# Rescheduling the interleaved side work: the spread of the second-layer sum, the first tile's row repeat and turn, and the tail of the last two tiles

A Trainium2 kernel in raw Bass, reviewed for correctness before it was run.

## The reference

~~~python
import numpy as np
import jax
import jax.numpy as jnp
def _softmax(x, axis=-1):
    return jax.nn.softmax(x, axis=axis)
def _gelu(x):
    return jax.nn.gelu(x, approximate=True)
def _silu(x):
    return jax.nn.silu(x)
def _sigmoid(x):
    return jax.nn.sigmoid(x)
def _layernorm(x, axis=-1, eps=1e-05):
    m = jnp.mean(x, axis=axis, keepdims=True)
    v = jnp.var(x, axis=axis, keepdims=True)
    return (x - m) / jnp.sqrt(v + eps)
def _scatter_add(tgt, idx, src, axis=0):
    return tgt.at[idx].add(src)
def _segment_sum(src, seg, n):
    return jax.ops.segment_sum(src, seg, n)
kernel_name = 'mk_dlrm_tower_d1_rec_r8_d3adf9'
def setup_inputs(seed: int=0):
    np.random.seed(seed)
    _w = jnp.asarray
    def _rec_inputs():
        import jax
        import jax.numpy as jnp
        _tk = jax.random.key(seed)
        dense_ctx = jax.random.normal(jax.random.fold_in(_tk, 190), (1024, 16), jnp.float32)
        ids = jnp.stack([jax.random.randint(jax.random.fold_in(_tk, 200 + f), (1024,), 0, v, jnp.int32) for f, v in enumerate([12500, 125000, 1250, 1000, 1250, 1250, 1000, 1000, 125000, 12500, 1250, 1250, 1000, 12500, 125000, 125000, 12500, 125000, 12500, 1250, 1250, 1250, 1000, 12500, 1000, 125000, 1250, 1250, 12500, 12500, 125000, 1250, 125000, 12500, 125000, 12500, 1000, 125000, 12500])], axis=1)
        tbl_0 = 0.05 * jax.random.normal(jax.random.fold_in(_tk, 500 + 0), (12500, 16), jnp.float32)
        tbl_1 = 0.05 * jax.random.normal(jax.random.fold_in(_tk, 500 + 1), (125000, 16), jnp.float32)
        tbl_2 = 0.05 * jax.random.normal(jax.random.fold_in(_tk, 500 + 2), (1250, 16), jnp.float32)
        tbl_3 = 0.05 * jax.random.normal(jax.random.fold_in(_tk, 500 + 3), (1000, 16), jnp.float32)
        tbl_4 = 0.05 * jax.random.normal(jax.random.fold_in(_tk, 500 + 4), (1250, 16), jnp.float32)
        tbl_5 = 0.05 * jax.random.normal(jax.random.fold_in(_tk, 500 + 5), (1250, 16), jnp.float32)
        tbl_6 = 0.05 * jax.random.normal(jax.random.fold_in(_tk, 500 + 6), (1000, 16), jnp.float32)
        tbl_7 = 0.05 * jax.random.normal(jax.random.fold_in(_tk, 500 + 7), (1000, 16), jnp.float32)
        tbl_8 = 0.05 * jax.random.normal(jax.random.fold_in(_tk, 500 + 8), (125000, 16), jnp.float32)
        tbl_9 = 0.05 * jax.random.normal(jax.random.fold_in(_tk, 500 + 9), (12500, 16), jnp.float32)
        tbl_10 = 0.05 * jax.random.normal(jax.random.fold_in(_tk, 500 + 10), (1250, 16), jnp.float32)
        tbl_11 = 0.05 * jax.random.normal(jax.random.fold_in(_tk, 500 + 11), (1250, 16), jnp.float32)
        tbl_12 = 0.05 * jax.random.normal(jax.random.fold_in(_tk, 500 + 12), (1000, 16), jnp.float32)
        tbl_13 = 0.05 * jax.random.normal(jax.random.fold_in(_tk, 500 + 13), (12500, 16), jnp.float32)
        tbl_14 = 0.05 * jax.random.normal(jax.random.fold_in(_tk, 500 + 14), (125000, 16), jnp.float32)
        tbl_15 = 0.05 * jax.random.normal(jax.random.fold_in(_tk, 500 + 15), (125000, 16), jnp.float32)
        tbl_16 = 0.05 * jax.random.normal(jax.random.fold_in(_tk, 500 + 16), (12500, 16), jnp.float32)
        tbl_17 = 0.05 * jax.random.normal(jax.random.fold_in(_tk, 500 + 17), (125000, 16), jnp.float32)
        tbl_18 = 0.05 * jax.random.normal(jax.random.fold_in(_tk, 500 + 18), (12500, 16), jnp.float32)
        tbl_19 = 0.05 * jax.random.normal(jax.random.fold_in(_tk, 500 + 19), (1250, 16), jnp.float32)
        tbl_20 = 0.05 * jax.random.normal(jax.random.fold_in(_tk, 500 + 20), (1250, 16), jnp.float32)
        tbl_21 = 0.05 * jax.random.normal(jax.random.fold_in(_tk, 500 + 21), (1250, 16), jnp.float32)
        tbl_22 = 0.05 * jax.random.normal(jax.random.fold_in(_tk, 500 + 22), (1000, 16), jnp.float32)
        tbl_23 = 0.05 * jax.random.normal(jax.random.fold_in(_tk, 500 + 23), (12500, 16), jnp.float32)
        tbl_24 = 0.05 * jax.random.normal(jax.random.fold_in(_tk, 500 + 24), (1000, 16), jnp.float32)
        tbl_25 = 0.05 * jax.random.normal(jax.random.fold_in(_tk, 500 + 25), (125000, 16), jnp.float32)
        tbl_26 = 0.05 * jax.random.normal(jax.random.fold_in(_tk, 500 + 26), (1250, 16), jnp.float32)
        tbl_27 = 0.05 * jax.random.normal(jax.random.fold_in(_tk, 500 + 27), (1250, 16), jnp.float32)
        tbl_28 = 0.05 * jax.random.normal(jax.random.fold_in(_tk, 500 + 28), (12500, 16), jnp.float32)
        tbl_29 = 0.05 * jax.random.normal(jax.random.fold_in(_tk, 500 + 29), (12500, 16), jnp.float32)
        tbl_30 = 0.05 * jax.random.normal(jax.random.fold_in(_tk, 500 + 30), (125000, 16), jnp.float32)
        tbl_31 = 0.05 * jax.random.normal(jax.random.fold_in(_tk, 500 + 31), (1250, 16), jnp.float32)
        tbl_32 = 0.05 * jax.random.normal(jax.random.fold_in(_tk, 500 + 32), (125000, 16), jnp.float32)
        tbl_33 = 0.05 * jax.random.normal(jax.random.fold_in(_tk, 500 + 33), (12500, 16), jnp.float32)
        tbl_34 = 0.05 * jax.random.normal(jax.random.fold_in(_tk, 500 + 34), (125000, 16), jnp.float32)
        tbl_35 = 0.05 * jax.random.normal(jax.random.fold_in(_tk, 500 + 35), (12500, 16), jnp.float32)
        tbl_36 = 0.05 * jax.random.normal(jax.random.fold_in(_tk, 500 + 36), (1000, 16), jnp.float32)
        tbl_37 = 0.05 * jax.random.normal(jax.random.fold_in(_tk, 500 + 37), (125000, 16), jnp.float32)
        tbl_38 = 0.05 * jax.random.normal(jax.random.fold_in(_tk, 500 + 38), (12500, 16), jnp.float32)
        _rk = jax.random.fold_in(_tk, 7)
        W_top1 = 0.0606339 * jax.random.normal(jax.random.fold_in(_tk, 801), (272, 512), jnp.float32)
        W_top2 = 0.0441942 * jax.random.normal(jax.random.fold_in(_tk, 802), (512, 256), jnp.float32)
        W_top3 = 0.0625 * jax.random.normal(jax.random.fold_in(_tk, 803), (256, 1), jnp.float32)
        b_top1 = jnp.zeros((512,), jnp.float32)
        b_top2 = jnp.zeros((256,), jnp.float32)
        return (dense_ctx, ids, tbl_0, tbl_1, tbl_2, tbl_3, tbl_4, tbl_5, tbl_6, tbl_7, tbl_8, tbl_9, tbl_10, tbl_11, tbl_12, tbl_13, tbl_14, tbl_15, tbl_16, tbl_17, tbl_18, tbl_19, tbl_20, tbl_21, tbl_22, tbl_23, tbl_24, tbl_25, tbl_26, tbl_27, tbl_28, tbl_29, tbl_30, tbl_31, tbl_32, tbl_33, tbl_34, tbl_35, tbl_36, tbl_37, tbl_38, W_top1, b_top1, W_top2, b_top2, W_top3)
    dense_ctx, ids, tbl_0, tbl_1, tbl_2, tbl_3, tbl_4, tbl_5, tbl_6, tbl_7, tbl_8, tbl_9, tbl_10, tbl_11, tbl_12, tbl_13, tbl_14, tbl_15, tbl_16, tbl_17, tbl_18, tbl_19, tbl_20, tbl_21, tbl_22, tbl_23, tbl_24, tbl_25, tbl_26, tbl_27, tbl_28, tbl_29, tbl_30, tbl_31, tbl_32, tbl_33, tbl_34, tbl_35, tbl_36, tbl_37, tbl_38, W_top1, b_top1, W_top2, b_top2, W_top3 = _rec_inputs()
    def _L0_rec_setup():
        import jax, jax.numpy as jnp
        import numpy as np
        B, M0, D = (256, 39, 16)
        CIN_SIZE = [128, 128]
        def _cin(inputs, weights):
            X0 = inputs
            Xi = inputs
            res = []
            for W in weights:
                mi = Xi.shape[1]
                z = jnp.einsum('bmd,bnd->bdmn', X0, Xi)
                z = z.reshape(z.shape[0], z.shape[1], M0 * mi)
                Xi = jnp.einsum('bdp,po->bod', z, W)
                res.append(Xi)
            res = jnp.concatenate(res, axis=1)
            return jnp.sum(res, axis=-1)
        key = jax.random.key(seed)
        k1, k2, k3 = jax.random.split(key, 3)
        inputs = jax.random.normal(k1, (B, M0, D), dtype=jnp.float32)
        W0 = jax.random.normal(k2, (M0 * M0, CIN_SIZE[0]), dtype=jnp.float32) * 0.05
        W1 = jax.random.normal(k3, (M0 * CIN_SIZE[0], CIN_SIZE[1]), dtype=jnp.float32) * 0.05
        return {'inputs': inputs, 'W0': W0, 'W1': W1}
    _L0_rec_all = _L0_rec_setup()
    _L0_rec_in = {k: v for k, v in _L0_rec_all.items() if k in ('W0', 'W1')}
    del _L0_rec_all
    return {'dense_ctx': dense_ctx, 'ids': ids, 'tbl_0': tbl_0, 'tbl_1': tbl_1, 'tbl_2': tbl_2, 'tbl_3': tbl_3, 'tbl_4': tbl_4, 'tbl_5': tbl_5, 'tbl_6': tbl_6, 'tbl_7': tbl_7, 'tbl_8': tbl_8, 'tbl_9': tbl_9, 'tbl_10': tbl_10, 'tbl_11': tbl_11, 'tbl_12': tbl_12, 'tbl_13': tbl_13, 'tbl_14': tbl_14, 'tbl_15': tbl_15, 'tbl_16': tbl_16, 'tbl_17': tbl_17, 'tbl_18': tbl_18, 'tbl_19': tbl_19, 'tbl_20': tbl_20, 'tbl_21': tbl_21, 'tbl_22': tbl_22, 'tbl_23': tbl_23, 'tbl_24': tbl_24, 'tbl_25': tbl_25, 'tbl_26': tbl_26, 'tbl_27': tbl_27, 'tbl_28': tbl_28, 'tbl_29': tbl_29, 'tbl_30': tbl_30, 'tbl_31': tbl_31, 'tbl_32': tbl_32, 'tbl_33': tbl_33, 'tbl_34': tbl_34, 'tbl_35': tbl_35, 'tbl_36': tbl_36, 'tbl_37': tbl_37, 'tbl_38': tbl_38, 'W_top1': W_top1, 'b_top1': b_top1, 'W_top2': W_top2, 'b_top2': b_top2, 'W_top3': W_top3, 'L0_rec_W0': _L0_rec_in['W0'], 'L0_rec_W1': _L0_rec_in['W1']}
def reference(dense_ctx, ids, tbl_0, tbl_1, tbl_2, tbl_3, tbl_4, tbl_5, tbl_6, tbl_7, tbl_8, tbl_9, tbl_10, tbl_11, tbl_12, tbl_13, tbl_14, tbl_15, tbl_16, tbl_17, tbl_18, tbl_19, tbl_20, tbl_21, tbl_22, tbl_23, tbl_24, tbl_25, tbl_26, tbl_27, tbl_28, tbl_29, tbl_30, tbl_31, tbl_32, tbl_33, tbl_34, tbl_35, tbl_36, tbl_37, tbl_38, W_top1, b_top1, W_top2, b_top2, W_top3, L0_rec_W0, L0_rec_W1):
    import jax
    import jax.numpy as jnp
    def _L0_rec_ref(inputs, W0, W1):
        import jax, jax.numpy as jnp
        import numpy as np
        B, M0, D = (256, 39, 16)
        CIN_SIZE = [128, 128]
        def _cin(inputs, weights):
            X0 = inputs
            Xi = inputs
            res = []
            for W in weights:
                mi = Xi.shape[1]
                z = jnp.einsum('bmd,bnd->bdmn', X0, Xi)
                z = z.reshape(z.shape[0], z.shape[1], M0 * mi)
                Xi = jnp.einsum('bdp,po->bod', z, W)
                res.append(Xi)
            res = jnp.concatenate(res, axis=1)
            return jnp.sum(res, axis=-1)
        return _cin(inputs, [W0, W1])
    e = jnp.stack([tbl_0[ids[:, 0]], tbl_1[ids[:, 1]], tbl_2[ids[:, 2]], tbl_3[ids[:, 3]], tbl_4[ids[:, 4]], tbl_5[ids[:, 5]], tbl_6[ids[:, 6]], tbl_7[ids[:, 7]], tbl_8[ids[:, 8]], tbl_9[ids[:, 9]], tbl_10[ids[:, 10]], tbl_11[ids[:, 11]], tbl_12[ids[:, 12]], tbl_13[ids[:, 13]], tbl_14[ids[:, 14]], tbl_15[ids[:, 15]], tbl_16[ids[:, 16]], tbl_17[ids[:, 17]], tbl_18[ids[:, 18]], tbl_19[ids[:, 19]], tbl_20[ids[:, 20]], tbl_21[ids[:, 21]], tbl_22[ids[:, 22]], tbl_23[ids[:, 23]], tbl_24[ids[:, 24]], tbl_25[ids[:, 25]], tbl_26[ids[:, 26]], tbl_27[ids[:, 27]], tbl_28[ids[:, 28]], tbl_29[ids[:, 29]], tbl_30[ids[:, 30]], tbl_31[ids[:, 31]], tbl_32[ids[:, 32]], tbl_33[ids[:, 33]], tbl_34[ids[:, 34]], tbl_35[ids[:, 35]], tbl_36[ids[:, 36]], tbl_37[ids[:, 37]], tbl_38[ids[:, 38]]], axis=1)
    z = _L0_rec_ref(e, L0_rec_W0, L0_rec_W1)
    z = z.reshape(z.shape[0], -1)
    h = jnp.concatenate([z, dense_ctx], axis=1)
    h = jnp.maximum(h @ W_top1 + b_top1, 0.0)
    h = jnp.maximum(h @ W_top2 + b_top2, 0.0)
    y = h @ W_top3
    return y
_drawn_inputs = setup_inputs
def setup_inputs(seed=0):
    import zlib
    import numpy as np
    out = dict(_drawn_inputs(seed))
    spreads = {'b_top1': (0.0, 0.1), 'b_top2': (0.0, 0.1)}
    factors = {'tbl_0': 4.712,
     'tbl_1': 5.207,
     'tbl_2': 5.066,
     'tbl_3': 4.874,
     'tbl_4': 5.196,
     'tbl_5': 5.279,
     'tbl_6': 4.806,
     'tbl_7': 5.016,
     'tbl_8': 5.053,
     'tbl_9': 4.888,
     'tbl_10': 5.094,
     'tbl_11': 4.835,
     'tbl_12': 4.853,
     'tbl_13': 4.452,
     'tbl_14': 4.94,
     'tbl_15': 5.047,
     'tbl_16': 5.196,
     'tbl_17': 5.011,
     'tbl_18': 5.234,
     'tbl_19': 5.466,
     'tbl_20': 5.028,
     'tbl_21': 4.985,
     'tbl_22': 4.766,
     'tbl_23': 4.891,
     'tbl_24': 4.906,
     'tbl_25': 4.864,
     'tbl_26': 5.044,
     'tbl_27': 5.024,
     'tbl_28': 4.844,
     'tbl_29': 4.995,
     'tbl_30': 5.049,
     'tbl_31': 4.489,
     'tbl_32': 4.917,
     'tbl_33': 5.208,
     'tbl_34': 4.932,
     'tbl_35': 5.17,
     'tbl_36': 4.866,
     'tbl_37': 5.147,
     'tbl_38': 5.235,
     'L0_rec_W1': 5.357}
    for name, (base, spread) in spreads.items():
        noise = np.random.default_rng([zlib.crc32(name.encode()), seed]).standard_normal(out[name].shape)
        drawn = base * np.exp(spread * noise) if base else spread * noise
        out[name] = jnp.asarray(drawn.astype(out[name].dtype))
    for name, factor in factors.items():
        out[name] = (out[name] * factor).astype(out[name].dtype)
    return out
~~~

## The kernel before

This version passed the check below.

~~~python
from contextlib import ExitStack
import numpy as np
import concourse.bass as bass
import concourse.mybir as mybir
FIELDS, DIM, BATCH, OUT = 39, 16, 1024, 128
TILE = 128
TILES, PAIRS = BATCH // TILE, BATCH // TILE // 2
CHUNKS = 4
COLS = TILE * DIM // CHUNKS
TURNS = (13, 0, 26)
SHIFTS = list(range(7))
STEPS = len(SHIFTS)
STACK = len(TURNS) * FIELDS
ROWS = [STACK if shift else 2 * FIELDS for shift in SHIFTS]
HEIGHT = STACK + max(SHIFTS) + 1
DS = 4
GROUP = 128 // DIM
GROUPS = 4
PART = 32
EXT = FIELDS + 1
CTX, H1, H2 = 16, 512, 256
Z_RING = 4
SUM_AT = {(1, 2): 2, (1, 3): 2, (1, 4): 2, (1, 5): 3, (1, 6): 4,
          (2, 0): 3, (2, 1): 2, (2, 2): 1, (2, 3): 2, (2, 4): 2, (2, 5): 2, (2, 6): 3,
          (3, 0): 3, (3, 1): 3, (3, 2): 2, (3, 3): 2, (3, 4): 1}
SUM_END = (3, 4)
H1_AT = [(3, 6), (0, 0), (0, 1), (0, 2)]
H2_AT = [(0, 4), (0, 5)]
Y_AT = (1, 0)
REPEAT_AT = (2, 5)
TURN_AT = [(2, 5), (2, 6)]
B_GROUPS = [1, 3]
BLOCK = 10
PER_BANK = 3
def is_small(rows):
    return rows % BLOCK == 0 and rows <= 128 * BLOCK
def build(nc, ctx_t, ids, small_ids, tables, w0_mn, w0_nm, w1, wt1, wt1_rest, wt2, bt2, wt3,
          ident, consts, out):
    f32, f32r, bf16, i32 = mybir.dt.float32, mybir.dt.float32r, mybir.dt.bfloat16, mybir.dt.int32
    ALU, ACT = mybir.AluOpType, mybir.ActivationFunctionType
    small = sum(is_small(table.shape[0]) for table in tables)
    banks = small // PER_BANK
    assert small == banks * PER_BANK
    with ExitStack() as ctx:
        def sbuf(name, shape, dt=f32):
            return ctx.enter_context(nc.sbuf_tensor(name, shape, dt))
        def sem(name):
            return ctx.enter_context(nc.semaphore(name))
        w0_sb = sbuf("w0_sb", [STACK, STEPS, OUT])
        w0_other = sbuf("w0_other", [STACK, STEPS, OUT])
        w0_hi = sbuf("w0_hi", [STACK, STEPS, OUT], f32r)
        w0_lo = sbuf("w0_lo", [STACK, STEPS, OUT], f32r)
        w1_sb = sbuf("w1_sb", [OUT, FIELDS, OUT])
        wt1_sb = sbuf("wt1_sb", [128, 2, H1])
        wt1_ctx = sbuf("wt1_ctx", [CTX + 1, H1])
        wt2_sb = sbuf("wt2_sb", [128, H1 // 128, H2])
        wt3_sb = sbuf("wt3_sb", [128, H2 // 128])
        bt2_sb = sbuf("bt2_sb", [128, H2 // 128])
        ident_sb = sbuf("ident_sb", [128, 128])
        consts_sb = sbuf("consts_sb", [128, GROUP + BLOCK + 1])
        mask_sb = consts_sb[:, 0:GROUP]
        numbers_sb = consts_sb[:, GROUP:GROUP + BLOCK]
        middle_sb = consts_sb[:, GROUP + BLOCK:]
        ids_sb = sbuf("ids_sb", [TILE, TILES, FIELDS], i32)
        ids_now = sbuf("ids_now", [TILE, 2, FIELDS], i32)
        rows_sb = sbuf("rows_sb", [TILE, 2, HEIGHT * DIM])
        gate_sb = sbuf("gate_sb", [1, 2])
        s_sb = sbuf("s_sb", [HEIGHT, 2, TILE, DIM])
        a_sb = sbuf("a_sb", [STACK, 2, COLS])
        z_sb = sbuf("z_sb", [STACK, Z_RING, COLS])
        z_hi = sbuf("z_hi", [STACK, Z_RING, COLS], f32r)
        z_lo = sbuf("z_lo", [STACK, Z_RING, COLS], f32r)
        x1t_sb = sbuf("x1t_sb", [OUT, COLS])
        x1g_sb = sbuf("x1g_sb", [128, GROUPS, OUT])
        xd_sb = sbuf("xd_sb", [128, 2, GROUPS, GROUP, EXT])
        z2_sb = sbuf("z2_sb", [OUT, TILE])
        ctx_sb = sbuf("ctx_sb", [CTX + 1, BATCH])
        h1_sb = sbuf("h1_sb", [128, H1 // 128, TILE])
        h2_sb = sbuf("h2_sb", [128, H2 // 128, TILE])
        y_sb = sbuf("y_sb", [1, TILES, TILE])
        with ExitStack() as early:
            def small_sbuf(name, shape, dt=f32):
                return early.enter_context(nc.sbuf_tensor(name, shape, dt))
            small_sb = small_sbuf("small_sb", [128, small, BLOCK * DIM + 1])
            small_ids_sb = small_sbuf("small_ids_sb", [128, small * TILE], i32)
            far_sb = small_sbuf("far_sb", [128, small * TILE])
            hot_sb = small_sbuf("hot_sb", [128, small * TILE])
            small_ids_f = small_sbuf("small_ids_f", [TILE, small])
            row_sb = small_sbuf("row_sb", [TILE, PER_BANK])
            row_hot_sb = small_sbuf("row_hot_sb", [TILE, PER_BANK, BLOCK])
            block_sb = small_sbuf("block_sb", [TILE, PER_BANK, BLOCK, DIM])
        b_sb = sbuf("b_sb", [STACK, 2, STEPS - 1, COLS])
        g_sb = sbuf("g_sb", [OUT, 2, EXT, TILE])
        acc = [ctx.enter_context(nc.psum_tensor(f"acc{k}", [128, COLS], f32)) for k in range(2)]
        turn = ctx.enter_context(nc.psum_tensor("turn", [128, COLS], f32))
        s_ps = [ctx.enter_context(nc.psum_tensor(f"s_ps{k}", [128, COLS], f32)) for k in range(2)]
        xg_ps = ctx.enter_context(nc.psum_tensor("xg_ps", [128, COLS], f32))
        g_ps = ctx.enter_context(nc.psum_tensor("g_ps", [128, COLS], f32))
        top_ps = ctx.enter_context(nc.psum_tensor("top_ps", [128, COLS], f32))
        hot_bank = [*acc, turn, *s_ps, xg_ps]
        first_s_ps = [*s_ps, g_ps, top_ps]
        ids_in = sem("ids_in")
        w0_in = sem("w0_in")
        consts_in = sem("consts_in")
        ident_in = sem("ident_in")
        small_ids_in = sem("small_ids_in")
        small_in = sem("small_in")
        far_ready = sem("far_ready")
        hot_ready = sem("hot_ready")
        middle_set = sem("middle_set")
        ids_cast = sem("ids_cast")
        row_step = sem("row_step")
        blocks_picked = sem("blocks_picked")
        block_masked = sem("block_masked")
        small_rows = sem("small_rows")
        top_in = sem("top_in")
        bias_in = sem("bias_in")
        w0_folded = sem("w0_folded")
        mask_set = sem("mask_set")
        ids_copied = sem("ids_copied")
        gate_passed = sem("gate_passed")
        gathered = [sem("gathered_even"), sem("gathered_odd")]
        rows_repeated = sem("rows_repeated")
        s_turned = sem("s_turned")
        s_ready = sem("s_ready")
        a_in = [sem("a_in_even"), sem("a_in_odd")]
        b_in = [[sem("b_early_in_even"), sem("b_later_in_even")], [sem("b_early_in_odd"), sem("b_later_in_odd")]]
        z_ready = sem("z_ready")
        zh_ready = sem("zh_ready")
        zl_ready = sem("zl_ready")
        w0_done = sem("w0_done")
        x1t_ready = sem("x1t_ready")
        x1_turned = sem("x1_turned")
        x1g_ready = sem("x1g_ready")
        xg_turned = sem("xg_turned")
        xd_ready = sem("xd_ready")
        g_done = sem("g_done")
        g_ready = sem("g_ready")
        top_done = sem("top_done")
        top_ready = sem("top_ready")
        stored = sem("stored")
        def wait(engine, semaphore, value):
            if isinstance(value, int) and value <= 0:
                return
            engine.wait_ge(semaphore, value)
        def all_gathered(i, u):
            return 16 * (FIELDS * (i + 1) - (small if u == 0 else 0))
        def by_pairs(engine, pair):
            pair(0, True, False)
            with engine.Fori(1, PAIRS - 1) as i:
                pair(i, False, False)
            pair(PAIRS - 1, False, True)
        block = ctx.enter_context(nc.Block())
        @block.sync
        def _(sp):
            sp.dma_start(ids_sb[:, :, :], ids.rearrange("(t p) f -> p t f", p=TILE)).then_inc(ids_in, 16)
            sp.dma_start(small_ids_sb[:, :], small_ids.to_broadcast([128, small * TILE])
                         ).then_inc(small_ids_in, 16)
            sp.dma_start(consts_sb[:, :], consts).then_inc(consts_in, 16)
            for f in range(small):
                blocks = tables[f].shape[0] // BLOCK
                sp.dma_start(small_sb[0:blocks, f, 0:BLOCK * DIM], tables[f].rearrange("(p h) d -> p (h d)", h=BLOCK)
                             ).then_inc(small_in, 16)
            sp.dma_start(ident_sb[:, :], ident).then_inc(ident_in, 16)
            for weights, dst in ((w0_mn, w0_sb), (w0_nm, w0_other)):
                short = weights.shape[0] - (STEPS - 1) * STACK
                sp.dma_start(dst[0:short, 0, :], weights[0:short, :]).then_inc(w0_in, 16)
                sp.dma_start(dst[:, 1:, :],
                             weights[short:, :].rearrange("(t p) o -> p t o", p=STACK)).then_inc(w0_in, 16)
            sp.dma_start(w1_sb[:, :, :], w1.rearrange("(m n) o -> n m o", n=OUT)).then_inc(top_in, 16)
            sp.dma_start(wt1_sb[:, :, :], wt1.rearrange("(c p) h -> p c h", p=128)).then_inc(top_in, 16)
            sp.dma_start(wt1_ctx[:, :], wt1_rest).then_inc(top_in, 16)
            sp.dma_start(wt2_sb[:, :, :], wt2.rearrange("(c p) h -> p c h", p=128)).then_inc(top_in, 16)
            sp.dma_start(wt3_sb[:, :], wt3).then_inc(top_in, 16)
            sp.dma_start(bt2_sb[:, :], bt2).then_inc(bias_in, 16)
            sp.dma_start(ctx_sb[:, :], ctx_t).then_inc(top_in, 16)
            def chunk(t, u, q):
                c = CHUNKS * t + q
                if q == 0:
                    sp.wait_ge(s_ready, 4 * (t + 1))
                wait(sp, z_ready, STEPS * (c - 1))
                columns = slice(PART * q, PART * (q + 1))
                for j, turned in enumerate(TURNS):
                    sp.dma_start(a_sb[j * FIELDS:(j + 1) * FIELDS, q % 2, :],
                                 s_sb[turned:turned + FIELDS, u, columns, :].rearrange("r b d -> r (b d)")
                                 ).then_inc(a_in[q % 2], 16)
                for k in range(1, STEPS):
                    sp.dma_start(b_sb[:, q % 2, k - 1, :],
                                 s_sb[SHIFTS[k]:SHIFTS[k] + STACK, u, columns, :].rearrange("r b d -> r (b d)")
                                 ).then_inc(b_in[q % 2][k >= B_GROUPS[1]], 16)
            def pair(i, first, last):
                for u in range(2):
                    for q in range(CHUNKS):
                        chunk(2 * i + u, u, q)
            by_pairs(sp, pair)
            sp.wait_ge(top_ready, 5 * TILES + 1)
            sp.dma_start(out, y_sb[:, :, :].rearrange("p j b -> p (j b)")).then_inc(stored, 16)
            sp.wait_ge(stored, 16)
        @block.gpsimd
        def _(pool):
            nc.gpsimd.memset(gate_sb[:, :], 0.0).then_inc(gate_passed, 1)
            pool.wait_ge(ids_in, 16)
            def pair(i, first, last):
                for u in range(2):
                    t = 2 * i + u
                    wait(pool, gathered[u], all_gathered(i - 1, u) if not first else 0)
                    nc.gpsimd.tensor_copy(ids_now[:, u, :], ids_sb[:, bass.ds(t, 1), :].rearrange(
                        "p t f -> p (t f)")).then_inc(ids_copied, 1)
                    pool.wait_ge(gate_passed, t + 1)
                    wait(pool, s_turned, 4 * (t - 1))
                    pool.wait_ge(ids_copied, t + 1)
                    nc.gpsimd.tensor_tensor(gate_sb[:, 1:2], gate_sb[:, 0:1], gate_sb[:, 0:1],
                                            ALU.add).then_inc(gate_passed, 1)
                    for f in range(small if first and u == 0 else 0, FIELDS):
                        nc.gpsimd.indirect_dma_start(
                            rows_sb[:, u, f * DIM:(f + 1) * DIM], None, tables[f],
                            bass.IndirectOffsetOnAxis(ap=ids_now[:, u, f:f + 1], axis=0)).then_inc(gathered[u], 16)
            by_pairs(pool, pair)
        @block.vector
        def _(dve):
            def small_setup():
                dve.wait_ge(consts_in, 16)
                nc.vector.tensor_copy(small_sb[:, :, BLOCK * DIM], middle_sb.to_broadcast([128, small])
                                      ).then_inc(middle_set, 1)
                dve.wait_ge(ids_in, 16)
                nc.vector.tensor_copy(small_ids_f[:, :], ids_sb[:, 0, 0:small]).then_inc(ids_cast, 1)
            def small_hot():
                dve.wait_ge(far_ready, 1)
                nc.vector.tensor_scalar(hot_sb[:, :], far_sb[:, :], BLOCK / 2, None, ALU.is_lt).then_inc(hot_ready, 1)
            def small_select():
                for n in range(banks):
                    fields = slice(n * PER_BANK, (n + 1) * PER_BANK)
                    blocks = hot_bank[n][:, 0:PER_BANK * (BLOCK * DIM + 1)].rearrange("p (f x) -> p f x", f=PER_BANK)
                    dve.wait_ge(blocks_picked, n + 1)
                    dve.wait_ge(ids_cast, 1)
                    wait(dve, row_step, 2 * n)
                    nc.vector.tensor_tensor(row_sb[:, :], small_ids_f[:, fields], blocks[:, :, BLOCK * DIM],
                                            ALU.add).then_inc(row_step, 1)
                    dve.wait_ge(row_step, 2 * n + 1)
                    wait(dve, block_masked, n)
                    shape = [TILE, PER_BANK, BLOCK]
                    nc.vector.tensor_tensor(row_hot_sb[:, :, :], row_sb[:, :].unsqueeze(2).to_broadcast(shape),
                                            numbers_sb.unsqueeze(1).to_broadcast(shape), ALU.is_equal
                                            ).then_inc(row_step, 1)
                    dve.wait_ge(row_step, 2 * n + 2)
                    wait(dve, small_rows, n)
                    nc.vector.tensor_tensor(
                        block_sb[:, :, :, :], blocks[:, :, 0:BLOCK * DIM].rearrange("p f (h d) -> p f h d", h=BLOCK),
                        row_hot_sb[:, :, :].unsqueeze(3).to_broadcast([TILE, PER_BANK, BLOCK, DIM]),
                        ALU.mult).then_inc(block_masked, 1)
                    dve.wait_ge(block_masked, n + 1)
                    nc.vector.tensor_reduce(
                        rows_sb[:, 0, fields.start * DIM:fields.stop * DIM].rearrange("p (f d) -> p f d", d=DIM),
                        block_sb[:, :, :, :].rearrange("p f h d -> p f d h"),
                        mybir.AxisListType.X, ALU.add).then_inc(small_rows, 1)
            def fold_weights():
                dve.wait_ge(w0_in, 64)
                nc.vector.tensor_tensor(w0_sb[:, 1:, :], w0_sb[:, 1:, :], w0_other[:, 1:, :],
                                        ALU.add).then_inc(w0_folded, 1)
                nc.vector.tensor_tensor(w0_sb[0:FIELDS, 0, :], w0_sb[0:FIELDS, 0, :],
                                        w0_other[0:FIELDS, 0, :], ALU.add).then_inc(w0_folded, 1)
                dve.wait_ge(w0_folded, 2)
                rows = ROWS[0]
                nc.vector.tensor_copy(w0_hi[:, 1:, :], w0_sb[:, 1:, :]).then_inc(w0_folded, 1)
                nc.vector.tensor_copy(w0_hi[0:rows, 0, :], w0_sb[0:rows, 0, :]).then_inc(w0_folded, 1)
                dve.wait_ge(w0_folded, 4)
                nc.vector.tensor_tensor(w0_lo[:, 1:, :], w0_sb[:, 1:, :], w0_hi[:, 1:, :].bitcast(f32),
                                        ALU.subtract).then_inc(w0_folded, 1)
                nc.vector.tensor_tensor(w0_lo[0:rows, 0, :], w0_sb[0:rows, 0, :],
                                        w0_hi[0:rows, 0, :].bitcast(f32), ALU.subtract).then_inc(w0_folded, 1)
            def repeat(u):
                size = FIELDS * DIM
                copies = rows_sb[:, u, size:3 * size].rearrange("p (c x) -> p c x", c=2)
                nc.vector.tensor_copy(copies, rows_sb[:, u, 0:size].unsqueeze(1).to_broadcast([TILE, 2, size])
                                      ).then_inc(rows_repeated, 1)
                nc.vector.tensor_copy(rows_sb[:, u, 3 * size:], rows_sb[:, u, 0:HEIGHT * DIM - 3 * size]
                                      ).then_inc(rows_repeated, 1)
            def product(t, u, q, s):
                c = CHUNKS * t + q
                rows, slot = ROWS[s], (q * STEPS + s) % Z_RING
                chunks = 2 * t + q // 2 + 1
                if s == 0:
                    dve.wait_ge(a_in[q % 2], 16 * len(TURNS) * chunks)
                elif s == B_GROUPS[0]:
                    dve.wait_ge(b_in[q % 2][0], 16 * (B_GROUPS[1] - B_GROUPS[0]) * chunks)
                elif s == B_GROUPS[1]:
                    dve.wait_ge(b_in[q % 2][1], 16 * (STEPS - B_GROUPS[1]) * chunks)
                wait(dve, zl_ready, STEPS * c + s - Z_RING + 1)
                if SHIFTS[s]:
                    shifted = b_sb[:, q % 2, s - 1, :]
                else:
                    shifted = s_sb[0:rows, u, PART * q:PART * (q + 1), :].rearrange("r b d -> r (b d)")
                nc.vector.tensor_tensor(z_sb[0:rows, slot, :], shifted, a_sb[0:rows, q % 2, :],
                                        ALU.mult).then_inc(z_ready, 1)
            def rest(c, q, s):
                rows, slot = ROWS[s], (q * STEPS + s) % Z_RING
                dve.wait_ge(zh_ready, STEPS * c + s + 1)
                wait(dve, w0_done, STEPS * c + s - Z_RING + 1)
                nc.vector.tensor_tensor(z_lo[0:rows, slot, :], z_sb[0:rows, slot, :],
                                        z_hi[0:rows, slot, :].bitcast(f32), ALU.subtract).then_inc(zl_ready, 1)
            def diagonal(c, q, half):
                if half == 0:
                    dve.wait_ge(xg_turned, c + 1)
                    wait(dve, g_done, GROUPS * (c - 1))
                g0, shape = 2 * half, [128, 2, GROUP, FIELDS]
                x = xg_ps[:, g0 * FIELDS:(g0 + 2) * FIELDS].rearrange("p (g m) -> p g m", g=2)
                nc.vector.tensor_tensor(
                    xd_sb[:, q % 2, g0:g0 + 2, :, 0:FIELDS], x.unsqueeze(2).to_broadcast(shape),
                    mask_sb.unsqueeze(1).unsqueeze(3).to_broadcast(shape), ALU.mult).then_inc(xd_ready, 1)
            def chunk(i, u, q, last_tile, carried):
                t = 2 * i + u
                c = CHUNKS * t + q
                for s in range(STEPS):
                    product(t, u, q, s)
                    if s >= 2:
                        rest(c, q, s - 2)
                    elif carried:
                        rest(c - 1, (q - 1) % CHUNKS, s + 5)
                    if s == 6:
                        diagonal(c, q, 0)
                    if s == 0 and carried:
                        diagonal(c - 1, (q - 1) % CHUNKS, 1)
                    if (q, s) == REPEAT_AT and not last_tile:
                        dve.wait_ge(gathered[1 - u], all_gathered(i + u, 1 - u))
                        repeat(1 - u)
            def pair(i, first, last):
                for u in range(2):
                    for q in range(CHUNKS):
                        chunk(i, u, q, last and u == 1, not (first and (u, q) == (0, 0)))
            small_setup()
            small_hot()
            small_select()
            fold_weights()
            dve.wait_ge(small_rows, banks)
            dve.wait_ge(gathered[0], all_gathered(0, 0))
            repeat(0)
            for n in (1, 3):
                dve.wait_ge(s_turned, n + 1)
                nc.vector.tensor_copy(s_sb[:, 0, :, DS * n:DS * (n + 1)], first_s_ps[n][0:HEIGHT, :].rearrange(
                    "r (d b) -> r b d", d=DS)).then_inc(s_ready, 1)
            by_pairs(dve, pair)
            diagonal(CHUNKS * TILES - 1, 3, 1)
            for s in (5, 6):
                rest(CHUNKS * TILES - 1, 3, s)
        @block.scalar
        def _(act):
            act.wait_ge(consts_in, 16)
            act.wait_ge(small_ids_in, 16)
            nc.scalar.activation(far_sb[:, :], small_ids_sb[:, :], ACT.Abs, bias=middle_sb).then_inc(far_ready, 1)
            for half in range(2):
                for g in range(GROUPS):
                    nc.scalar.copy(xd_sb[:, half, g, :, FIELDS], mask_sb).then_inc(mask_set, 1)
            act.wait_ge(bias_in, 16)
            nc.scalar.copy(y_sb[:, 0, 0:1], bt2_sb[0:1, 0:1]).then_inc(top_ready, 1)
            def keep_s(t, u, n, bank):
                act.wait_ge(s_turned, 4 * t + n + 1)
                if n == 0:
                    wait(act, z_ready, STEPS * CHUNKS * (t - 1))
                    wait(act, xg_turned, CHUNKS * (t - 1))
                nc.scalar.copy(s_sb[:, u, :, DS * n:DS * (n + 1)],
                               bank[0:HEIGHT, :].rearrange("r (d b) -> r b d", d=DS)).then_inc(s_ready, 1)
            def keep_zh(c, q, s):
                rows, slot = ROWS[s], (q * STEPS + s) % Z_RING
                act.wait_ge(z_ready, STEPS * c + s + 1)
                wait(act, w0_done, STEPS * c + s - Z_RING + 1)
                nc.scalar.copy(z_hi[0:rows, slot, :], z_sb[0:rows, slot, :]).then_inc(zh_ready, 1)
            def keep_x1t(c, q):
                act.wait_ge(w0_done, STEPS * (c + 1))
                wait(act, x1_turned, c)
                nc.scalar.copy(x1t_sb[:, :], acc[q % 2][:, :]).then_inc(x1t_ready, 1)
            def keep_x1g(c):
                act.wait_ge(x1_turned, c + 1)
                wait(act, g_done, GROUPS * c)
                nc.scalar.copy(x1g_sb[:, :, :], turn[:, :].rearrange("p (g n) -> p g n", g=GROUPS)
                               ).then_inc(x1g_ready, 1)
            def keep_g(t, u, q, g):
                act.wait_ge(g_done, GROUPS * (CHUNKS * t + q) + g + 1)
                b0 = (q * GROUPS + g) * GROUP
                nc.scalar.copy(g_sb[:, u, :, b0:b0 + GROUP].rearrange("n m b -> n b m"),
                               g_ps[:, 0:GROUP * EXT].rearrange("n (b m) -> n b m", m=EXT)).then_inc(g_ready, 1)
            def keep_z2(t):
                act.wait_ge(top_done, 4 * t + 1)
                nc.scalar.copy(z2_sb[:, :], top_ps[:, 0:TILE]).then_inc(top_ready, 1)
            def keep_h1(t):
                act.wait_ge(top_done, 4 * t + 2)
                nc.scalar.activation(h1_sb[:, :, :].rearrange("p k b -> p (k b)"), top_ps[:, :],
                                     ACT.Relu).then_inc(top_ready, 1)
            def keep_h2(t):
                act.wait_ge(top_done, 4 * t + 3)
                for k in range(H2 // 128):
                    nc.scalar.activation(h2_sb[:, k, :], top_ps[:, k * TILE:(k + 1) * TILE], ACT.Relu,
                                         bias=bt2_sb[:, k:k + 1]).then_inc(top_ready, 1)
            def keep_y(t):
                act.wait_ge(top_done, 4 * t + 4)
                nc.scalar.copy(y_sb[:, bass.ds(t, 1), :].rearrange("p t b -> p (t b)"),
                               top_ps[0:1, 0:TILE]).then_inc(top_ready, 1)
            def place(t, u, q, back):
                return (t, u, q - back) if q >= back else (t - 1, 1 - u, q - back + CHUNKS)
            def chunk(i, u, q, first, last):
                t = 2 * i + u
                c = CHUNKS * t + q
                last_tile = last and u == 1
                has_before = not (first and (u, q) == (0, 0))
                has_two_before = has_before and not (first and (u, q) == (0, 1))
                tile_0 = first and u == 0
                def behind(q, s):
                    if (q, s) in TURN_AT and not last_tile:
                        for k in range(2):
                            keep_s(t + 1, 1 - u, 2 * TURN_AT.index((q, s)) + k, s_ps[k])
                    if (q, s) == SUM_END and not tile_0:
                        keep_z2(t - 1)
                    if not first:
                        if (q, s) == H1_AT[-1]:
                            keep_h1(t - 2)
                        if (q, s) == H2_AT[-1]:
                            keep_h2(t - 2)
                        if (q, s) == Y_AT:
                            keep_y(t - 2)
                keep_zh(c, q, 0)
                if has_two_before:
                    keep_g(*place(t, u, q, 2), 3)
                if q:
                    behind(q - 1, 5)
                keep_zh(c, q, 1)
                if has_before:
                    keep_x1t(c - 1, (q - 1) % CHUNKS)
                if q:
                    behind(q - 1, 6)
                keep_zh(c, q, 2)
                if has_before:
                    keep_x1g(c - 1)
                behind(q, 0)
                keep_zh(c, q, 3)
                behind(q, 1)
                for s in (4, 5, 6):
                    keep_zh(c, q, s)
                    if has_before:
                        keep_g(*place(t, u, q, 1), s - 4)
                    behind(q, s - 2)
            def pair(i, first, last):
                for u in range(2):
                    for q in range(CHUNKS):
                        chunk(i, u, q, first, last)
            for n in (0, 2):
                keep_s(0, 0, n, first_s_ps[n])
            by_pairs(act, pair)
            keep_g(TILES - 1, 1, 2, 3)
            keep_x1t(CHUNKS * TILES - 1, 3)
            keep_x1g(CHUNKS * TILES - 1)
            keep_h1(TILES - 2)
            for g in range(GROUPS):
                keep_g(TILES - 1, 1, 3, g)
            keep_h2(TILES - 2)
            keep_y(TILES - 2)
            keep_z2(TILES - 1)
            keep_h1(TILES - 1)
            keep_h2(TILES - 1)
            keep_y(TILES - 1)
        @block.tensor
        def _(pe):
            def turn_rows(u, n, bank):
                rows = rows_sb[:, u, :].rearrange("p (r d) -> p d r", d=DIM)
                for k in range(DS):
                    last = nc.tensor.transpose(bank[0:HEIGHT, k * TILE:(k + 1) * TILE],
                                               rows[:, DS * n + k, :], ident_sb[:, :])
                last.then_inc(s_turned, 1)
            def turn_s(t, u, half):
                for k in range(2):
                    if half == 0 and k == 0:
                        pe.wait_ge(rows_repeated, 2 * (t + 1))
                    if half == 1:
                        pe.wait_ge(s_ready, 4 * t + k + 1)
                    turn_rows(u, 2 * half + k, s_ps[k])
            def weigh(c, q, s):
                pe.wait_ge(zl_ready, STEPS * c + s + 1)
                if s == 0:
                    wait(pe, x1t_ready, c - 1)
                if s == 2:
                    wait(pe, xd_ready, 2 * c)
                rows, slot = ROWS[s], (q * STEPS + s) % Z_RING
                terms = [(w0_lo, z_hi), (w0_hi, z_hi), (w0_hi, z_lo)]
                for n, (w, z) in enumerate(terms):
                    last = nc.tensor.matmul(acc[q % 2][:, :], w[0:rows, s, :], z[0:rows, slot, :],
                                            start=(s == 0 and n == 0), stop=(s == STEPS - 1 and n == 2))
                last.then_inc(w0_done, 1)
            def turn_x(u, q):
                for g in range(GROUPS):
                    b0 = (q * GROUPS + g) * GROUP
                    last = nc.tensor.transpose(xg_ps[:, g * FIELDS:(g + 1) * FIELDS],
                                               s_sb[0:FIELDS, u, b0:b0 + GROUP, :].rearrange("k b d -> k (b d)"),
                                               ident_sb[0:FIELDS, 0:FIELDS])
                last.then_inc(xg_turned, 1)
            def turn_x1(c):
                pe.wait_ge(x1t_ready, c + 1)
                wait(pe, x1g_ready, c)
                for g in range(GROUPS):
                    last = nc.tensor.transpose(turn[:, g * OUT:(g + 1) * OUT],
                                               x1t_sb[:, g * 128:(g + 1) * 128], ident_sb[:, :])
                last.then_inc(x1_turned, 1)
            def g_group(c, q, g):
                if g == 0:
                    pe.wait_ge(x1g_ready, c + 1)
                if g % 2 == 0:
                    pe.wait_ge(xd_ready, 2 * c + g // 2 + 1)
                wait(pe, g_ready, GROUPS * c + g)
                nc.tensor.matmul(g_ps[:, 0:GROUP * EXT], x1g_sb[:, g, :],
                                 xd_sb[:, q % 2, g, :, :].rearrange("p b m -> p (b m)"),
                                 start=True, stop=True).then_inc(g_done, 1)
            def sum_x2(t, u, m0, m1):
                if m0 == 0:
                    pe.wait_ge(top_ready, 5 * t + 1)
                    pe.wait_ge(g_ready, CHUNKS * GROUPS * (t + 1))
                for m in range(m0, m1):
                    last = nc.tensor.matmul(top_ps[:, 0:TILE], w1_sb[:, m, :], g_sb[:, u, m, :],
                                            start=(m == 0), stop=(m == FIELDS - 1))
                if m1 == FIELDS:
                    last.then_inc(top_done, 1)
            def hidden_1(t, u, k):
                if k == 0:
                    pe.wait_ge(top_ready, 5 * t + 2)
                h = slice(k * 128, (k + 1) * 128)
                dst = top_ps[:, k * TILE:(k + 1) * TILE]
                nc.tensor.matmul(dst, wt1_sb[:, 0, h], g_sb[:, u, FIELDS, :], start=True, stop=False)
                nc.tensor.matmul(dst, wt1_sb[:, 1, h], z2_sb[:, :], start=False, stop=False)
                last = nc.tensor.matmul(dst, wt1_ctx[:, h], ctx_sb[:, bass.ds(t * TILE, TILE)],
                                        start=False, stop=True)
                if k == H1 // 128 - 1:
                    last.then_inc(top_done, 1)
            def hidden_2(t, k):
                if k == 0:
                    pe.wait_ge(top_ready, 5 * t + 3)
                for n in range(H1 // 128):
                    last = nc.tensor.matmul(top_ps[:, k * TILE:(k + 1) * TILE], wt2_sb[:, n, k * 128:(k + 1) * 128],
                                            h1_sb[:, n, :], start=(n == 0), stop=(n == H1 // 128 - 1))
                if k == H2 // 128 - 1:
                    last.then_inc(top_done, 1)
            def output(t):
                pe.wait_ge(top_ready, 5 * t + 5)
                for n in range(H2 // 128):
                    last = nc.tensor.matmul(top_ps[0:1, 0:TILE], wt3_sb[:, n:n + 1], h2_sb[:, n, :],
                                            start=(n == 0), stop=(n == H2 // 128 - 1))
                last.then_inc(top_done, 1)
            def last_layers(t, u, q, s, first):
                if (q, s) in SUM_AT and not (first and u == 0):
                    m0 = sum(n for at, n in SUM_AT.items() if at < (q, s))
                    sum_x2(t - 1, 1 - u, m0, m0 + SUM_AT[q, s])
                if (q, s) == H1_AT[0] and not (first and u == 0):
                    hidden_1(t - 1, 1 - u, 0)
                if first:
                    return
                if (q, s) in H1_AT[1:]:
                    hidden_1(t - 2, u, H1_AT.index((q, s)))
                if (q, s) in H2_AT:
                    hidden_2(t - 2, H2_AT.index((q, s)))
                if (q, s) == Y_AT:
                    output(t - 2)
            def chunk(i, u, q, first, last):
                t = 2 * i + u
                c = CHUNKS * t + q
                last_tile = last and u == 1
                has_before = not (first and (u, q) == (0, 0))
                def side(s):
                    if has_before and s == 0:
                        turn_x1(c - 1)
                    if has_before and s >= 2 and s < 6:
                        g_group(c - 1, (q - 1) % 4, s - 2)
                    if s == 2:
                        turn_x(u, q)
                    if (q, s) in TURN_AT and not last_tile:
                        turn_s(t + 1, 1 - u, TURN_AT.index((q, s)))
                    last_layers(t, u, q, s, first)
                for s in range(STEPS):
                    weigh(c, q, s)
                    side(s)
            def pick_blocks():
                width = BLOCK * DIM + 1
                pe.wait_ge(hot_ready, 1)
                pe.wait_ge(small_in, 16 * small)
                pe.wait_ge(middle_set, 1)
                for n in range(banks):
                    for k in range(PER_BANK):
                        f = n * PER_BANK + k
                        blocks = tables[f].shape[0] // BLOCK
                        last = nc.tensor.matmul(hot_bank[n][:, k * width:(k + 1) * width],
                                                hot_sb[0:blocks, f * TILE:(f + 1) * TILE],
                                                small_sb[0:blocks, f, :], start=True, stop=True)
                    last.then_inc(blocks_picked, 1)
            def pair(i, first, last):
                for u in range(2):
                    for q in range(CHUNKS):
                        chunk(i, u, q, first, last)
            pick_blocks()
            pe.wait_ge(ident_in, 16)
            pe.wait_ge(rows_repeated, 2)
            pe.wait_ge(small_rows, banks)
            for n in range(4):
                turn_rows(0, n, first_s_ps[n])
            pe.wait_ge(w0_folded, 6)
            pe.wait_ge(mask_set, 2 * GROUPS)
            pe.wait_ge(top_in, 96)
            pe.wait_ge(s_ready, 4)
            by_pairs(pe, pair)
            for k in range(1, 4):
                hidden_1(TILES - 2, 0, k)
            turn_x1(CHUNKS * TILES - 1)
            for k in range(2):
                hidden_2(TILES - 2, k)
            for g in range(GROUPS):
                g_group(CHUNKS * TILES - 1, 3, g)
            output(TILES - 2)
            sum_x2(TILES - 1, 1, 0, FIELDS)
            for k in range(4):
                hidden_1(TILES - 1, 1, k)
            for k in range(2):
                hidden_2(TILES - 1, k)
            output(TILES - 1)
def _constants():
    mask = np.zeros((GROUP, DIM, GROUP), np.float32)
    for b in range(GROUP):
        mask[b, :, b] = 1
    return {"ident": np.eye(128, dtype=np.float32),
            "consts": np.concatenate([mask.reshape(128, GROUP), np.tile(np.arange(BLOCK) - (BLOCK - 1) / 2, (128, 1)),
                                      -(BLOCK * np.arange(128)[:, None] + (BLOCK - 1) / 2)], 1, dtype=np.float32)}
def kernel(**inputs):
    import concourse.bacc as _bacc
    from concourse.bass_utils import run_bass_kernel_spmd as _run
    nc = _bacc.Bacc("TRN2", target_bir_lowering=False, num_devices=1)
    tables = [np.asarray(inputs[f"tbl_{f}"]) for f in range(FIELDS)]
    order = sorted(range(FIELDS), key=lambda f: (not is_small(tables[f].shape[0]), f))
    small = sum(is_small(table.shape[0]) for table in tables)
    ids = np.asarray(inputs["ids"])[:, order]
    w0 = np.asarray(inputs["L0_rec_W0"]).reshape(FIELDS, FIELDS, OUT)[order][:, order]
    m = np.arange(FIELDS)
    pairs = [((m + turned) % FIELDS, (m + shift) % FIELDS) for k, shift in enumerate(SHIFTS)
             for turned in TURNS[:ROWS[k] // FIELDS]]
    wt1 = np.asarray(inputs["W_top1"])
    arrays = {
        "in_ctx_t": np.concatenate([np.asarray(inputs["dense_ctx"]).T, np.ones((1, BATCH), np.float32)]),
        "in_ids": ids,
        "in_small_ids": ids[:TILE, :small].T.reshape(1, -1),
        "in_w0_mn": np.concatenate([w0[a, b] for a, b in pairs]),
        "in_w0_nm": np.concatenate([w0[b, a] for k, (a, b) in enumerate(pairs) if k != 1]),
        "in_w1": np.asarray(inputs["L0_rec_W1"]).reshape(FIELDS, OUT, OUT)[order].reshape(FIELDS * OUT, OUT),
        "in_wt1": wt1[:2 * OUT], "in_wt1_rest": np.concatenate([wt1[2 * OUT:], np.asarray(inputs["b_top1"])[None]]),
        "in_wt2": np.asarray(inputs["W_top2"]), "in_bt2": np.asarray(inputs["b_top2"]).reshape(-1, 128).T,
        "in_wt3": np.asarray(inputs["W_top3"]).reshape(-1, 128).T,
    }
    arrays.update({f"in_{n}": a for n, a in _constants().items()})
    arrays.update({f"in_tbl_{n}": tables[f] for n, f in enumerate(order)})
    arrays = {n: np.ascontiguousarray(a) for n, a in arrays.items()}
    ap = {n[3:]: nc.dram_tensor(n, a.shape, mybir.dt.from_np(a.dtype), kind="ExternalInput").ap()
          for n, a in arrays.items()}
    out = nc.dram_tensor("out_y", (1, BATCH), mybir.dt.float32, kind="ExternalOutput").ap()
    build(nc, ap["ctx_t"], ap["ids"], ap["small_ids"], [ap[f"tbl_{f}"] for f in range(FIELDS)], ap["w0_mn"], ap["w0_nm"],
          ap["w1"], ap["wt1"], ap["wt1_rest"], ap["wt2"], ap["bt2"], ap["wt3"],
          ap["ident"], ap["consts"], out)
    r = _run(nc, [arrays], core_ids=[0])
    return np.asarray(r.results[0]["out_y"]).reshape(BATCH, 1)
~~~

## The change

The change moves side work to slots where TensorE and ScalarE should stall less, without changing any arithmetic. In the first tile the repeat and turn of the next tile's rows move from chunk 2 to the start of chunk 3, which gives the first full set of gathers more time to land; later tiles keep the old slots. The second-layer sum is spread so that fewer matmuls share the end of chunk 2 with the row turn. In the tail, the top layers of tile 6 are interleaved with the last four `g_group` calls, so each engine has work while the other drains a bank.

~~~diff
--- before.py
+++ after.py
@@ -20,16 +20,16 @@
 EXT = FIELDS + 1
 CTX, H1, H2 = 16, 512, 256
 Z_RING = 4
 SUM_AT = {(1, 2): 2, (1, 3): 2, (1, 4): 2, (1, 5): 3, (1, 6): 4,
-          (2, 0): 3, (2, 1): 2, (2, 2): 1, (2, 3): 2, (2, 4): 2, (2, 5): 2, (2, 6): 3,
-          (3, 0): 3, (3, 1): 3, (3, 2): 2, (3, 3): 2, (3, 4): 1}
-SUM_END = (3, 4)
+          (2, 0): 3, (2, 1): 2, (2, 2): 1, (2, 3): 2, (2, 4): 1, (2, 5): 1, (2, 6): 1,
+          (3, 0): 3, (3, 1): 3, (3, 2): 3, (3, 3): 3, (3, 4): 3}
+SUM_END = max(SUM_AT)
 H1_AT = [(3, 6), (0, 0), (0, 1), (0, 2)]
 H2_AT = [(0, 4), (0, 5)]
 Y_AT = (1, 0)
-REPEAT_AT = (2, 5)
-TURN_AT = [(2, 5), (2, 6)]
+REPEAT_AT = {True: (3, 0), False: (2, 5)}
+TURN_AT = {True: [(3, 0), (3, 1)], False: [(2, 5), (2, 6)]}
 B_GROUPS = [1, 3]
 BLOCK = 10
 PER_BANK = 3
 def is_small(rows):
@@ -306,11 +306,12 @@
                 x = xg_ps[:, g0 * FIELDS:(g0 + 2) * FIELDS].rearrange("p (g m) -> p g m", g=2)
                 nc.vector.tensor_tensor(
                     xd_sb[:, q % 2, g0:g0 + 2, :, 0:FIELDS], x.unsqueeze(2).to_broadcast(shape),
                     mask_sb.unsqueeze(1).unsqueeze(3).to_broadcast(shape), ALU.mult).then_inc(xd_ready, 1)
-            def chunk(i, u, q, last_tile, carried):
+            def chunk(i, u, q, first, last_tile, carried):
                 t = 2 * i + u
                 c = CHUNKS * t + q
+                tile_0 = first and u == 0
                 for s in range(STEPS):
                     product(t, u, q, s)
                     if s >= 2:
                         rest(c, q, s - 2)
@@ -319,15 +320,15 @@
                     if s == 6:
                         diagonal(c, q, 0)
                     if s == 0 and carried:
                         diagonal(c - 1, (q - 1) % CHUNKS, 1)
-                    if (q, s) == REPEAT_AT and not last_tile:
+                    if (q, s) == REPEAT_AT[tile_0] and not last_tile:
                         dve.wait_ge(gathered[1 - u], all_gathered(i + u, 1 - u))
                         repeat(1 - u)
             def pair(i, first, last):
                 for u in range(2):
                     for q in range(CHUNKS):
-                        chunk(i, u, q, last and u == 1, not (first and (u, q) == (0, 0)))
+                        chunk(i, u, q, first, last and u == 1, not (first and (u, q) == (0, 0)))
             small_setup()
             small_hot()
             small_select()
             fold_weights()
@@ -403,11 +404,11 @@
                 has_before = not (first and (u, q) == (0, 0))
                 has_two_before = has_before and not (first and (u, q) == (0, 1))
                 tile_0 = first and u == 0
                 def behind(q, s):
-                    if (q, s) in TURN_AT and not last_tile:
+                    if (q, s) in TURN_AT[tile_0] and not last_tile:
                         for k in range(2):
-                            keep_s(t + 1, 1 - u, 2 * TURN_AT.index((q, s)) + k, s_ps[k])
+                            keep_s(t + 1, 1 - u, 2 * TURN_AT[tile_0].index((q, s)) + k, s_ps[k])
                     if (q, s) == SUM_END and not tile_0:
                         keep_z2(t - 1)
                     if not first:
                         if (q, s) == H1_AT[-1]:
@@ -449,10 +450,12 @@
             keep_x1g(CHUNKS * TILES - 1)
             keep_h1(TILES - 2)
             for g in range(GROUPS):
                 keep_g(TILES - 1, 1, 3, g)
-            keep_h2(TILES - 2)
-            keep_y(TILES - 2)
+                if g == 1:
+                    keep_h2(TILES - 2)
+                elif g == 2:
+                    keep_y(TILES - 2)
             keep_z2(TILES - 1)
             keep_h1(TILES - 1)
             keep_h2(TILES - 1)
             keep_y(TILES - 1)
@@ -558,17 +561,18 @@
                 t = 2 * i + u
                 c = CHUNKS * t + q
                 last_tile = last and u == 1
                 has_before = not (first and (u, q) == (0, 0))
+                tile_0 = first and u == 0
                 def side(s):
                     if has_before and s == 0:
                         turn_x1(c - 1)
                     if has_before and s >= 2 and s < 6:
                         g_group(c - 1, (q - 1) % 4, s - 2)
                     if s == 2:
                         turn_x(u, q)
-                    if (q, s) in TURN_AT and not last_tile:
-                        turn_s(t + 1, 1 - u, TURN_AT.index((q, s)))
+                    if (q, s) in TURN_AT[tile_0] and not last_tile:
+                        turn_s(t + 1, 1 - u, TURN_AT[tile_0].index((q, s)))
                     last_layers(t, u, q, s, first)
                 for s in range(STEPS):
                     weigh(c, q, s)
                     side(s)
@@ -602,13 +606,14 @@
             by_pairs(pe, pair)
             for k in range(1, 4):
                 hidden_1(TILES - 2, 0, k)
             turn_x1(CHUNKS * TILES - 1)
-            for k in range(2):
-                hidden_2(TILES - 2, k)
             for g in range(GROUPS):
                 g_group(CHUNKS * TILES - 1, 3, g)
-            output(TILES - 2)
+                if g in (0, 1):
+                    hidden_2(TILES - 2, g)
+                elif g == 2:
+                    output(TILES - 2)
             sum_x2(TILES - 1, 1, 0, FIELDS)
             for k in range(4):
                 hidden_1(TILES - 1, 1, k)
             for k in range(2):
~~~

## The check

The check is the build for the chip, then a run in the instruction-level simulator with its race detector on. The run must end, and the outputs must be finite and agree with the reference within bounds. The ways it can end:

A. it passes
B. a data race: two accesses to the same memory (SBUF, PSUM or DRAM) that nothing orders, a PSUM bank conflict among them
C. a semaphore race: a wait that different increments can meet, or an increment or clear that is not ordered with a wait and can change what the wait sees
D. deadlock or hang: instructions wait on each other for ever, whether the build finds the cycle, the simulator stops, or the run times out
E. NaN or inf turns up in an output or on the way
F. wrong values: finite, but they differ from the reference by more than the check allows
G. a read of memory that was never written or still holds another tile's data, or an access out of bounds
H. the build refuses the kernel: no space, an operand or instruction that the hardware rules do not allow, or a check of the builder such as low-precision accumulation
I. the chip stops the program with an error

## The review, before the run

**Tile 0's moved turn (most rewritten order).** `REPEAT_AT` and `TURN_AT` are now keyed by `tile_0 = first and u == 0`. That is a Python bool on DVE, ACT and PE alike, so the three engines agree, and the `Fori` body always takes `False`.

ACT calls `behind` for (3,0) and (3,1) inside chunk 3. It never calls it for (3,5) or (3,6), and no moved slot lands there.

Chunk 3 of tile 0 (c = 3), traced for a cycle:
- DVE at s=0 runs product, `rest(2,5)`, `diagonal`, then waits `gathered[1]` ≥ 16·39 = 624. Pool issues tile 1's 39 gathers with `wait(pool, s_turned, 4 * (t - 1))` = 0, so they depend on no later turn.
- PE: `weigh(3,0)` needs `zl_ready` 22, which comes from DVE at s=2, after the repeat. `turn_x1(2)` needs `x1t_ready` 3. `turn_s` half 0 needs `rows_repeated` 4, already given.
- ACT: `keep_zh` 0, 1 and 2 with `keep_x1t(2)` and `keep_x1g(2)` come first. `keep_x1g(2)` needs `x1_turned` 3, issued before the turn. Then `keep_s` waits `s_turned` 5 and 6.
- PE: `weigh(3,1)` needs `zl_ready` 23, so `zh_ready` 23, which ACT gave before `behind(3,0)`. Half 1 waits `s_ready` 5 and 6, both given by then.
- ACT: `keep_zh(3,3)` needs `z_ready` 25 and `w0_done` 21, then `s_turned` 7 and 8. DVE's product 3 needs `zl_ready` 21 and SP's `b_in` loads, which wait for no later step than `z_ready` 14. No cycle.

**Buffers at the moved turn.** `rows_sb` slot 1 and `s_sb` slot 1 have no earlier user. `s_ps` was drained before `pe.wait_ge(s_ready, 4)`; half 1 is guarded by `pe.wait_ge(s_ready, 4 * t + k + 1)`. SP waits `s_ready` 8 for tile 1, still produced in tile 0. DVE and ACT both increment `s_ready`, but only for the first four, and PE waits for 4 before the turn that lets ACT make the fifth.

**Second-layer sum.** The new counts are 13 in chunk 1, 3+2+1+2+1+1+1 = 11 in chunk 2 and 15 in chunk 3: 39 in all. `m0` is the prefix sum, so each m is taken once and in the same order. `max(SUM_AT)` is (3,4), as before, which ACT visits at s=6. `top_ps` gets no other group between (1,2) and (3,4). `g_sb[:, 1-u]` is not rewritten until the next tile's chunk 1, after `hidden_1` has read it.

**Tail.**
- PE `g_group(31,3,0)`: `x1g_ready` 32, `xd_ready` 63, `g_ready` 124, all met without later PE work.
- `hidden_2(6,0)` waits `top_ready` 33: 1 + 5·6 + z2 + h1. ACT runs `keep_h1(6)` before the g loop.
- `g_group` 1 waits `g_ready` 125 from `keep_g` 0. `hidden_2(6,1)` raises `top_done` to 27.
- ACT `keep_g` 1, then `keep_h2(6)` at 27, giving `top_ready` 35.
- PE `g_group` 2 waits `xd_ready` 64 (DVE's trailing `diagonal`, whose second half has no wait) and `g_ready` 126. `output(6)` waits 35 and raises `top_done` to 28.
- ACT `keep_g` 2, then `keep_y(6)` at 28, giving `top_ready` 36. `g_group` 3 waits 127. `sum_x2(7)` waits 36 and `g_ready` 128.

The PE and ACT orders match one for one. `g_ps` and `top_ps` are separate banks, so the `start=True` of a `g_group` cannot disturb `hidden_2`; the skill's PSUM page limits that clear to one bank.

**Safe in a line each.** DVE's new `first` parameter is passed in the right position. Shapes, allocation and dtypes are untouched. Pool's later gathers wait on `s_turned` `4 * (t - 1)`, that is 4 and 8 for tiles 2 and 3 and so on, values that the change leaves as they are. Numerics are identical.

The least trust goes to the three-way handshake at (3,0) and (3,1) of tile 0, but the counts close.

Chances: A 94%, B 2%, C 1%, D 2%, E 0.2%, F 0.4%, G 0.2%, H 0.1%, I 0.1%.

Forecast: A

## The result

The version passed the check.

## An earlier try

An earlier version of this change deadlocked:

~~~text
DeadlockException: Deadlock detected!
simulate(): machine quiescent with 17 timeline(s) still parked — deadlock:
  core 0 I-1600: parked on SemWait { wait: SyncWait { sync_type: semaphore, id: 132, ant_name: Some("zh_ready"), wait_mode: sem_ge_reg, wait_value: None, wait_reg: Some("DVE_tmp_1597") }, receive_overhead_ns: 11 }
  core 0 I-210: parked on SemWait { wait: SyncWait { sync_type: semaphore, id: 131, ant_name: Some("z_ready"), wait_mode: sem_ge_reg, wait_value: None, wait_reg: Some("SP_tmp_207") }, receive_overhead_ns: 0 }
  core 0 I-2844: parked on SemWait { wait: SyncWait { sync_type: semaphore, id: 136, ant_name: Some("x1_turned"), wait_mode: sem_ge_reg, wait_value: None, wait_reg: Some("Activation_tmp_2800") }, receive_overhead_ns: 4 }
  core 0 I-4298: parked on DeviceAcquire { device: Engine { engine: PE, component: WAIT_STAGE }, role: OTHER, parts: DeviceParts { mask: 65535, mode: 0 } }
  core 0 I-4298: parked on SemWait { wait: SyncWait { sync_type: semaphore, id: 143, ant_name: Some("top_ready"), wait_mode: sem_ge_imm, wait_value: Some(2), wait_reg: None }, receive_overhead_ns: 29 }
[cut]
~~~

From that version to this one:

~~~diff
--- before.py
+++ after.py
@@ -22,7 +22,7 @@
 Z_RING = 4
 SUM_AT = {(1, 2): 2, (1, 3): 2, (1, 4): 2, (1, 5): 3, (1, 6): 4,
           (2, 0): 3, (2, 1): 2, (2, 2): 1, (2, 3): 2, (2, 4): 1, (2, 5): 1, (2, 6): 1,
-          (3, 0): 3, (3, 1): 3, (3, 2): 2, (3, 3): 2, (3, 4): 2, (3, 5): 3}
+          (3, 0): 3, (3, 1): 3, (3, 2): 3, (3, 3): 3, (3, 4): 3}
 SUM_END = max(SUM_AT)
 H1_AT = [(3, 6), (0, 0), (0, 1), (0, 2)]
 H2_AT = [(0, 4), (0, 5)]
~~~

## Which parts matter

Each of these was run through the same check:

- the change without its part at lines 24 to 26 (from `(2, 0): 3, (2, 1): 2, (2, 2): 1, (2, 3): 2, (2, 4): 2, (2, 5): 2, (2, `) of the kernel before: passed the check

## Why

**The end of the sum.** This is the place that had already failed. ACT reaches `behind(q, s)` for s up to 4 inside chunk q. It reaches s = 5 and 6 only from the next chunk, through `if q: behind(q - 1, 5)` and `if q: behind(q - 1, 6)`. After chunk 3 the next chunk has q = 0, so `behind(3, 5)` and `behind(3, 6)` are never called.

The earlier try ended `SUM_AT` at (3, 5), so `max(SUM_AT)` was (3, 5) and the in-loop `keep_z2` never ran. The matmuls were complete in both versions: 13 + 11 + 15 = 39.

In code order for tile 1, chunk 3:
- PE runs `sum_x2(0, …)` to its end at (3, 5), then `weigh(7, 6)`, then `hidden_1(0, …)` at (3, 6). That waits for `top_ready` ≥ 5·0 + 2 = 2.
- ACT had given only the initial 1. The second increment is `keep_z2(0)`, which ACT's code no longer contained. PE's printed park is `top_ready` with value 2.
- ACT went on to chunk 8. `keep_x1t(7)` passes with `w0_done` 56 and `x1_turned` 7. `keep_x1g(7)` needs `x1_turned` 8, from `turn_x1(7)`, which stands after `hidden_1` on PE. ACT's printed park is on `x1_turned`.
- DVE then lacks `keep_zh(8, 3)`, so `rest(8, 3)` stops at `zh_ready` 60. SP at c = 10 needs `z_ready` 63, while DVE has given 62. The printed parks name both semaphores; the values 60 and 63 are counted out here, because the print shows registers.

The version that passed ends the sum at (3, 4). ACT calls `behind(q, s - 2)` at s = 6, and PE finishes the sum before `hidden_1` at (3, 6). That one line is the whole difference between the deadlock and the pass.

**Tile 0's turn.** The new slots (3, 0) and (3, 1) are also ones ACT reaches within chunk 3. All three engines key on `tile_0 = first and u == 0`. DVE repeats at (3, 0) before `rest(3, 0)` gives `zl_ready` 22, and PE needs that 22 for `weigh(3, 0)` ahead of `turn_s`. ACT takes `keep_x1g(2)` before `behind(3, 0)`, as PE takes `turn_x1(2)` before `turn_s`. A slot at (3, 5) would have lost its `keep_s` for the reason above (not run).

**The tail.** PE runs `g_group` 0, `hidden_2(6, 0)`, `g_group` 1, `hidden_2(6, 1)`, `g_group` 2, `output(6)`, `g_group` 3. ACT runs `keep_g` 0, `keep_g` 1, `keep_h2(6)`, `keep_g` 2, `keep_y(6)`, `keep_g` 3.

Moving only PE's half would hang (not run). `output(6)` stands before `g_group` 3 on PE and waits for `top_ready` 35 from `keep_h2(6)`. In the old ACT order `keep_h2(6)` stands after `keep_g` 3, which waits for that `g_group`.

**What the runs leave open.** With the old sum table the rest of the change passed, so the new spread is not needed for the pass. The moved turn and the new tail were not run apart from each other. No run shows whether any part is faster.

## On a chip

The order of the moved work rests on semaphore counts in the code, which do not depend on how fast the gathers land, so nothing shown suggests a different answer on a chip. Whether the first tile's later turn really saves a wait on the gathers is a matter of chip timing, and nothing shown settles it.

## The review in hindsight

The forecast was right. The deciding step was to list which slots ACT actually visits: "It never calls it for (3,5) or (3,6), and no moved slot lands there", followed by "`max(SUM_AT)` is (3,4), as before, which ACT visits at s=6". That is exactly the property the earlier try lacked, and the review reached it from the code alone.

The review's least trust went to the handshake at (3,0) and (3,1) of tile 0. The runs show that the end slot of the sum was where this change had gone wrong; the review closed that place correctly but gave it one line. It did not spell out the consequence of missing the slot: PE's `hidden_1` at (3,6) left waiting for `top_ready` with no engine to raise it. Its tail trace, matching PE and ACT step by step, holds.

## What to carry to other kernels

When a schedule table moves an event to another slot, list for each engine the slots its code really visits; one engine may handle the last slots of a round late or skip them at the round's end. A correct total, 39 matmuls in both versions here, does not show that the partner's step still exists. When work is interleaved on one engine, move the other engine's steps in the same order and check each wait against what stands before it on both sides.
